# A change to a kernel

A Trainium2 kernel in Tile for eight cores. Each change is traced through the code before it is run; then its result is given, and at the end why.

## The inputs

From the reference program:

~~~python
kernel_name = 'mk_perceiver_d1_seqx_r4_db39cf'
~~~

The reference program's inputs, by name, type and shape, before any split over the cores:

~~~text
x: bfloat16 [1, 256, 1024]
ctx_4096: bfloat16 [1, 4096, 1024]
L0_xattn_Wq: bfloat16 [1024, 4096]
L0_xattn_Wk: bfloat16 [1024, 512]
L0_xattn_Wv: bfloat16 [1024, 512]
L0_xattn_Wo: bfloat16 [4096, 1024]
L0_attn_qkv_w: bfloat16 [12288, 1024]
L0_attn_out_w: bfloat16 [1024, 4096]
L0_attn_gate_w: bfloat16 [4096, 1024]
L0_attn_norm_w: bfloat16 [4096]
L0_ffn_A: bfloat16 [4, 16, 1024]
L0_ffn_B: bfloat16 [4, 1024, 16]
L0_ffn_Wr: bfloat16 [4, 1024]
~~~

## The kernel

This version passes the check below.

~~~python
import math
import numpy as np
import ml_dtypes
import concourse.bass as bass
from concourse import mybir
BF = mybir.dt.bfloat16
F32 = mybir.dt.float32
ACT = mybir.ActivationFunctionType
ALU = mybir.AluOpType
CORES = ("core_a", "core_b", "hbm")
def input_shard_spec():
    return {
        "ctx_4096": (None, CORES, None),
        "L0_xattn_Wq": (None, CORES),
        "L0_xattn_Wo": (CORES, None),
        "L0_attn_qkv_w": (CORES, None),
        "L0_attn_out_w": (None, CORES),
        "L0_attn_gate_w": (CORES, None),
        "L0_attn_norm_w": (CORES,),
    }
def _decay_table():
    H = 32
    base = 1.0 / 2.0 ** (8.0 / H)
    factor = 1.0 - 1 / (32 - 1 + 1e-05) + 1e-05
    slope = base ** (np.arange(H) + 1.0) * factor
    f = np.arange(256)
    diff = f[None, :] - np.arange(128)[:, None]
    d = 0.125 * np.where(diff >= 0, np.exp(-slope[:, None, None] * np.maximum(diff, 0)), 0.0)
    d = d.reshape(8, 4, 128, 2, 128).transpose(0, 2, 3, 1, 4).reshape(8, 128, 1024)
    return np.ascontiguousarray(d).astype(ml_dtypes.bfloat16)
def kernel(tc, ins, outs):
    nc = tc.nc
    x = ins["x"][0]
    ctx = ins["ctx_4096"][0]
    Wq, Wk, Wv, Wo = (ins["L0_xattn_" + n] for n in ("Wq", "Wk", "Wv", "Wo"))
    qkv_w, out_w, gate_w, norm_w = (ins["L0_attn_" + n] for n in ("qkv_w", "out_w", "gate_w", "norm_w"))
    A, B, Wr = (ins["L0_ffn_" + n] for n in ("A", "B", "Wr"))
    out = outs[0][0]
    cbf = np.zeros((128, 256), np.float32)
    cbf[:, :128] = np.eye(128)
    cbf[:, 128:] = 1.0
    cst_bf = nc.inline_tensor(cbf.astype(ml_dtypes.bfloat16), name="cst_bf")
    a = np.arange(128)
    cst_m = nc.inline_tensor(((a[:, None] % 16 == a[None, :] % 16) * 0.125).astype(np.float32), name="cst_m")
    cst_d = nc.inline_tensor(_decay_table(), name="cst_d")
    from contextlib import ExitStack
    with ExitStack() as es:
        E = es.enter_context
        pool = E(tc.sbuf_pool(name="main", bufs=1))
        pp = E(tc.sbuf_pool(name="pt", bufs=8))
        sm = E(tc.sbuf_pool(name="small", bufs=1))
        phase = ExitStack()
        bank = [phase.enter_context(tc.psum_pool(name="pa", bufs=8))]
        def T(name, shape, dt=BF, p=None, tag=None):
            return (p or pool).tile(shape, dt, name=name, tag=tag or name)
        def PT():
            return bank[0].tile([128, 1024], BF, name="t", tag="t")
        def PF():
            return bank[0].tile([128, 512], F32, name="t", tag="t")
        E(tc.manual_schedule(engines={mybir.EngineType.PE, mybir.EngineType.Activation, mybir.EngineType.DVE, mybir.EngineType.Pool}))
        pid = nc.gpsimd.partition_id()
        cb = T("cb", [128, 256])
        xs = T("xs", [128, 2, 1024], tag="xs")
        cx = T("cx", [128, 4, 1024])
        wk = T("wk", [128, 8, 512])
        wv = T("wv", [128, 8, 512])
        wkg = T("wkg", [128, 8, 128])
        wvg = T("wvg", [128, 8, 128])
        wq = T("wq", [128, 8, 512])
        wo = T("wo", [128, 4, 1024])
        X = [None if j in (0, 1, 3, 4) else T("X%d" % j, [128, 64, 32]) for j in range(8)]
        ow = T("ow", [128, 8, 512])
        nw = T("nw", [128, 4])
        dt_ = T("dt", [128, 2, 4, 128])
        mm = T("mm", [128, 128], F32)
        aw = T("aw", [72, 1024])
        bnat = T("bnat", [128, 8, 64])
        xown = [T("xown%d" % t, [128, 128]) for t in range(2)]
        cr = ctx.rearrange("(p k) c -> p k c", k=4)
        wkr = Wk.rearrange("(k p) n -> p k n", p=128)
        wvr = Wv.rearrange("(k p) n -> p k n", p=128)
        nc.sync.dma_start(out=cx[:, 0, :], in_=cr[:, 0, :])
        nc.scalar.dma_start(out=cb[:], in_=cst_bf[:, :])
        nc.sync.dma_start(out=cx[:, 1, :], in_=cr[:, 1, :])
        nc.scalar.dma_start(out=cx[:, 2, :], in_=cr[:, 2, :])
        nc.sync.dma_start(out=cx[:, 3, :], in_=cr[:, 3, :])
        for i in range(4):
            (nc.scalar, nc.sync)[i % 2].dma_start(out=wk[:, 2 * i : 2 * i + 2, :], in_=wkr[:, 2 * i : 2 * i + 2, :])
        nc.sync.dma_start(out=xs[:], in_=x.rearrange("(t p) c -> p t c", t=2))
        for i in range(2):
            nc.sync.dma_start(out=wv[:, 4 * i : 4 * i + 4, :], in_=wvr[:, 4 * i : 4 * i + 4, :])
        nc.sync.dma_start(out=wq[:], in_=Wq.rearrange("(k p) n -> p k n", p=128))
        warm = sm.tile([128, 1], F32, name="warm")
        nc.vector.memset(warm[:], 0.0)
        wz = T("wz", [128, 512], tag="oS")
        nc.vector.memset(wz[:], 0.0)
        f = PF()
        for _ in range(6):
            nc.tensor.matmul(f[:], lhsT=wz[:, 0:128], rhs=wz[:], start=True, stop=True)
        nc.scalar.activation(out=warm[:], in_=warm[:], func=ACT.Exp)
        g = pid // 2
        gs = nc.gpsimd.snap(g * 128)
        nc.gpsimd.tensor_copy(out=wkg[:], in_=wk[:, :, bass.ds(gs, 128)])
        JS = (2, 0, 1, 3, 4, 5, 6, 7)
        SYNC = mybir.DependencyInfo(mybir.DependencyClass.Sync, mybir.DependencyReason.DATA)
        def late(o, i, after, eng=nc.sync):
            d = eng.dma_start(out=o, in_=i)
            tc.add_manual_dep(d.ins, after.ins.name, SYNC, reason="bulk loads behind the exchanges of K and V")
        def load_x(j, after):
            for J in range(4):
                c = 128 * j + 32 * J
                late(X[j][32 * J : 32 * J + 32, 0:48, :], qkv_w[:, c : c + 32].rearrange("(B a) e -> a B e", a=32), after)
        def loads_after_k(after):
            late(wo[:], Wo.rearrange("(h p) n -> p h n", p=128), after)
            load_x(2, after)
        def loads_after_v(after):
            pid_sp = nc.sync.partition_id()
            late(aw[0:64, :], A.rearrange("e r c -> (e r) c"), after)
            late(aw[64:68, :], Wr[:, :], after)
            late(aw[68:72, :], Wr[:, :], after)
            for j in JS[1:]:
                load_x(j, after)
            for t in range(2):
                late(xown[t][:], x[bass.ds(pid_sp * 16 + 128 * t, 16), :].rearrange("p (j n) -> j p n", j=8), after)
            late(mm[:], cst_m[:, :], after)
            for j in JS:
                for J in range(4):
                    c = 128 * j + 32 * J
                    late(X[j][32 * J : 32 * J + 32, 48:64, :], gate_w[:, c : c + 32].rearrange("(B a) e -> a B e", a=32), after)
            with nc.allow_non_contiguous_dma(reason="512 gains"):
                late(nw[:], norm_w.rearrange("(h p) -> p h", p=128), after)
            late(dt_[:].rearrange("p k h f -> p (k h f)"), cst_d[bass.ds(pid_sp, 1), :, :].rearrange("o p f -> p (o f)"), after)
            owr = out_w.rearrange("(k p) n -> p k n", p=128)
            for k in range(4):
                late(ow[:, 2 * k : 2 * k + 2, :], owr[:, 2 * k : 2 * k + 2, :], after)
            for e in range(4):
                late(bnat[:, :, e * 16 : e * 16 + 16], B[e].rearrange("(k p) r -> p k r", p=128), after)
        ident = cb[:, 0:128]
        ones = cb[:, 128:256]
        mhalf = T("mhalf", [128, 1], F32, sm)
        nc.gpsimd.memset(mhalf[:], -0.5)
        kb = T("kb", [128, 8, 512])
        vb = T("vb", [128, 8, 4, 128])
        kr = T("kr", [128, 8, 512])
        vr = T("vr", [128, 8, 512])
        pair = lambda name, shape, dt=BF, tag=None: [T("%s%d" % (name, t), shape, dt, tag=tag and "%s%d" % (tag, t)) for t in range(2)]
        y1 = pair("y1_", [128, 8, 128], tag="y")
        y1r = pair("y1r", [128, 8, 128])
        ho = pair("ho", [128, 8, 16])
        hT = pair("hT", [128, 8, 8, 16])
        y2 = pair("y2_", [128, 8, 128], tag="y")
        y2r = pair("y2r", [128, 8, 128])
        ss = pair("ss", [128, 8], F32)
        ssr = pair("ssr", [128, 8], F32)
        ex = pair("ex", [128, 72], F32)
        exr = pair("exr", [16, 8, 72], F32)
        fo = pair("fo", [128, 128])
        far = [T("far%d" % k, [128, 8 if k == 0 else 4, 128]) for k in range(3)]
        cc = E(
            tc.collective(
                replica_groups=[list(range(8))],
                shared_outs=[kr[:], vr[:]] + [b[t][:] for b in (y1r, hT, y2r, ssr, exr) for t in range(2)] + [f[:] for f in far],
                sems=15,
            )
        )
        def xchg(k, dst, src, **kw):
            inc = cc.remote_dma_broadcast_einops(dst, src, remote_sem=cc.sems[k], **kw)
            cc.wait_inc(cc.sems[k], inc, acquire=[dst])
        def ln_stats(src, n):
            st = sm.tile([128, 2, 6], F32, name="st%d" % n)
            mv = sm.tile([128, 2], F32, name="mv%d" % n)
            rs = sm.tile([128, 1], F32, name="rs%d" % n)
            for h in range(2):
                nc.vector.bn_stats(out=st[:, h, :], in_=src[:, h * 512 : h * 512 + 512])
            nc.vector.bn_aggr(out=mv[:], in_=st[:].rearrange("p a b -> p (a b)"))
            nc.vector.tensor_scalar(out=rs[:], in0=mv[:, 1:2], scalar1=1e-5, scalar2=None, op0=ALU.add)
            nc.gpsimd.tensor_tensor(out=rs[:], in0=rs[:], in1=mhalf[:], op=ALU.pow)
            return mv, rs
        def ln_apply(src, dst, mv, rs):
            nc.vector.tensor_scalar(out=dst, in0=src, scalar1=mv[:, 0:1], scalar2=rs[:], op0=ALU.subtract, op1=ALU.mult)
        xn = T("xn", [128, 2, 1024], tag="xn")
        xT = T("xT", [128, 8, 2, 128], tag="xT")
        cT = T("cT", [128, 8, 4, 128], tag="cT")
        for k in range(4):
            tp = PT()
            for j in range(8):
                nc.tensor.transpose(tp[:, j * 128 : j * 128 + 128], cx[:, k, j * 128 : j * 128 + 128], ident)
            (nc.scalar.copy if k % 2 else nc.vector.tensor_copy)(out=cT[:, :, k, :], in_=tp[:].rearrange("p (j n) -> p j n", j=8))
        ln = [ln_stats(xs[:, t, :], t) for t in range(2)]
        nc.gpsimd.tensor_copy(out=wvg[:], in_=wv[:, :, bass.ds(gs, 128)])
        ks = [PF() for _ in range(4)]
        def k_mm(gi, j):
            nc.tensor.matmul(ks[gi][:], lhsT=wk[:, j, gi * 128 : gi * 128 + 128], rhs=cT[:, j].rearrange("p k n -> p (k n)"), start=j == 0, stop=j == 7)
        for j in range(4):
            for gi in range(4):
                k_mm(gi, j)
        for gi in range(4):
            for j in range(4, 8):
                k_mm(gi, j)
            nc.vector.tensor_copy(out=kb[:, 2 * gi, :], in_=ks[gi][:])
            nc.scalar.copy(out=kb[:, 2 * gi + 1, :], in_=ks[gi][:])
        xchg(0, kr[:], kb[:], rearrange="R p S f -> S p R f")
        loads_after_k(cc.last_trigger)
        for t in range(2):
            ln_apply(xs[:, t, :], xn[:, t, :], *ln[t])
        vb2 = vb[:].rearrange("p (g u) k d -> p g u k d", u=2)
        def v_rows(k):
            f = PF()
            for j in range(8):
                nc.tensor.matmul(f[:], lhsT=cT[:, j, k, :], rhs=wv[:, j, :], start=j == 0, stop=j == 7)
            fv = f[:].rearrange("p (g d) -> p g d", g=4)
            nc.vector.tensor_copy(out=vb2[:, :, 0, k, :], in_=fv)
            nc.scalar.copy(out=vb2[:, :, 1, k, :], in_=fv)
        for k in range(3):
            v_rows(k)
        for t in range(2):
            tp = PT()
            for j in range(8):
                nc.tensor.transpose(tp[:, j * 128 : j * 128 + 128], xn[:, t, j * 128 : j * 128 + 128], ident)
            (nc.scalar.copy if t % 2 else nc.vector.tensor_copy)(out=xT[:, :, t, :], in_=tp[:].rearrange("p (j n) -> p j n", j=8))
        v_rows(3)
        xchg(1, vr[:], vb[:].rearrange("p s k d -> p s (k d)"), rearrange="R p S f -> S p R f")
        X01 = T("X01", [128, 2, 64, 32], tag="vb")
        X[0:2] = [X01[:, j] for j in range(2)]
        X34 = T("X34", [128, 2, 64, 32], tag="wq")
        X[3:5] = [X34[:, j] for j in range(2)]
        v_sent = cc.last_trigger
        loads_after_v(v_sent)
        qT = T("qT", [128, 2, 4, 128])
        for u in range(2):
            f = PF()
            for h in range(2):
                for j in range(8):
                    nc.tensor.matmul(f[:, h * 256 : h * 256 + 256], lhsT=wq[:, j, (2 * u + h) * 128 : (2 * u + h) * 128 + 128], rhs=xT[:, j].rearrange("p t n -> p (t n)"), start=j == 0, stop=j == 7)
            (nc.scalar.copy, nc.vector.tensor_copy)[u](out=qT[:, :, 2 * u : 2 * u + 2, :].rearrange("p t h n -> p h t n"), in_=f[:].rearrange("p (h t n) -> p h t n", h=2, t=2))
        kl = T("kl", [128, 256])
        vl = T("vl", [128, 256])
        f = PF()
        for j in range(8):
            nc.tensor.matmul(f[:, 0:256], lhsT=wkg[:, j, :], rhs=xT[:, j].rearrange("p t n -> p (t n)"), start=j == 0, stop=j == 7)
        nc.vector.tensor_copy(out=kl[:], in_=f[:, 0:256])
        f = PF()
        for t in range(2):
            for j in range(8):
                nc.tensor.matmul(f[:, t * 128 : t * 128 + 128], lhsT=xT[:, j, t, :], rhs=wvg[:, j, :], start=j == 0, stop=j == 7)
        nc.vector.tensor_copy(out=vl[:], in_=f[:, 0:256])
        ktiles = [(kl, kl[:, t * 128 : t * 128 + 128], vl[:, t * 128 : t * 128 + 128]) for t in range(2)]
        for k in range(4):
            for r in range(8):
                ktiles.append((kr, kr[:, r, k * 128 : k * 128 + 128], vr[:, r, k * 128 : k * 128 + 128]))
        NK = len(ktiles)
        scale = 1.0 / math.sqrt(128.0)
        phase.close()
        phase = ExitStack()
        po = E(tc.psum_pool(name="po", bufs=1, side="right", reuse_waits="tile"))
        bank[0] = E(tc.psum_pool(name="pm", bufs=1, side="right", reuse_waits="tile"))
        ps = phase.enter_context(tc.psum_pool(name="ps", bufs=3, reuse_waits="tile"))
        o = [PF(), po.tile([128, 512], F32, name="o1")]
        pts = []
        acc = pair("acc", [128, 3, 1024])
        NP = NK // 2
        GROUPS = ((nc.vector, (0, 3, 4, 6, 7)), (nc.vector, (9, 10, 12, 13, 15)), (nc.gpsimd, (1, 2, 5, 8, 11, 14)))
        def scores(n):
            t, i = divmod(n, NP)
            s = ps.tile([128, 1024], F32, name="s", tag="s")
            for u in range(2):
                nc.tensor.matmul(s[:, u * 512 : u * 512 + 512], lhsT=ktiles[2 * i + u][1], rhs=qT[:, t].rearrange("p h n -> p (h n)"), start=True, stop=True)
            p = pp.tile([128, 1024], BF, name="p", tag="p")
            nc.scalar.activation(out=p[:], in_=s[:], func=ACT.Exp, scale=scale)
            pts.append(p)
        def sums(n):
            t, i = divmod(n, NP)
            for k, (eng, members) in enumerate(GROUPS):
                if i in members[1:]:
                    first = i == members[1]
                    eng.tensor_add(out=acc[t][:, k, :], in0=pts[t * NP + members[0]][:] if first else acc[t][:, k, :], in1=pts[n][:])
        def av(n):
            t, i = divmod(n, NP)
            for u in range(2):
                nc.tensor.matmul(o[t][:], lhsT=ktiles[2 * i + u][2], rhs=pts[n][:, u * 512 : u * 512 + 512], start=i == 0 and u == 0, stop=i == NP - 1 and u == 1)
        wT = [T("wT%d" % k, [128, 2, 2048], tag=g) for k, g in enumerate(("cx", "cT", "wk", "wv"))]
        def w_cols(j, n0, n1):
            return wT[j // 2][:, j % 2, n0:n1]
        TRANSPOSES = [(j, k) for j in JS for k in range(3)] + [(j, 3) for j in JS]
        nblk = 0
        def blocks(n):
            nonlocal nblk
            for j, k in TRANSPOSES[nblk : nblk + n]:
                nc.vector.transpose(w_cols(j, 512 * k, 512 * k + 512), X[j][:, 16 * k : 16 * k + 16, :].rearrange("p b e -> p (b e)"))
            nblk += n
        def o_block(h, cp):
            tp = PT()
            for j in range(8):
                nc.tensor.transpose(tp[:, j * 128 : j * 128 + 128], ow[:, j, h * 128 : h * 128 + 128], ident)
            cp(out=owT[:, h, :], in_=tp[:])
        ENG = (mybir.EngineType.PE, mybir.EngineType.Activation, mybir.EngineType.DVE, mybir.EngineType.Pool, mybir.EngineType.SP)
        def in_range(sums, n):
            ok = sm.tile([128, 4], F32, name="ok%d" % n)
            okb = sm.tile([128, 1], BF, name="okb%d" % n)
            nc.vector.tensor_scalar(out=ok[:], in0=sums, scalar1=1e-18, scalar2=None, op0=ALU.is_ge)
            nc.vector.scalar_tensor_tensor(out=ok[:], in0=sums, scalar=1e18, in1=ok[:], op0=ALU.is_le, op1=ALU.mult)
            nc.vector.tensor_reduce(out=okb[:], in_=ok[:], axis=mybir.AxisListType.X, op=ALU.min)
            return okb
        def exact(q, dst):
            mx = pp.tile([128, 1024], BF, name="p", tag="p")[:, 0:512]
            sd = T("sd", [128, 3, 512], F32, tag="acc0")
            mb = T("mb", [128, 512], F32, tag="xs")
            mq8 = sm.tile([128, 4], BF, name="mq8", tag="mq8")
            def each(body):
                for t in range(2):
                    body(kl[:, t * 128 : t * 128 + 128], vl[:, t * 128 : t * 128 + 128])
                with tc.For_i(0, 4096, 128) as i:
                    body(kr[:].rearrange("p r f -> p (r f)")[:, bass.ds(i, 128)], vr[:].rearrange("p r f -> p (r f)")[:, bass.ds(i, 128)])
            def score(kap):
                f = PF()
                nc.tensor.matmul(f[:], lhsT=kap, rhs=q, start=True, stop=True)
                return f
            def pass_max(kap, vap):
                nc.vector.tensor_max(out=mx, in0=score(kap)[:], in1=mx)
            def pass_sum(kap, vap):
                nc.vector.tensor_sub(out=sd[:, 0, :], in0=score(kap)[:], in1=mb[:])
                p = pp.tile([128, 1024], BF, name="p", tag="p")
                nc.scalar.activation(out=p[:, 0:512], in_=sd[:, 0, :], func=ACT.Exp, scale=scale)
                for n, w in ((1, vap), (2, ones)):
                    f = PF()
                    nc.tensor.matmul(f[:], lhsT=w, rhs=p[:, 0:512], start=True, stop=True)
                    nc.vector.tensor_add(out=sd[:, n, :], in0=f[:], in1=sd[:, n, :])
            nc.vector.memset(mx, -3.0e38)
            each(pass_max)
            tp = PT()
            for c in range(4):
                nc.tensor.transpose(tp[:, c * 128 : c * 128 + 128], mx[:, c * 128 : c * 128 + 128], ident)
            nc.vector.tensor_reduce(out=mq8[:], in_=tp[:, 0:512].rearrange("p (c k) -> p c k", c=4), axis=mybir.AxisListType.X, op=ALU.max)
            f = PF()
            for c in range(4):
                nc.tensor.matmul(f[:, c * 128 : c * 128 + 128], lhsT=mq8[:, c : c + 1].to_broadcast([128, 128]), rhs=ident, start=True, stop=True)
            nc.vector.tensor_copy(out=mb[:], in_=f[:])
            nc.vector.memset(sd[:, 1:3, :], 0.0)
            each(pass_sum)
            nc.vector.reciprocal(out=sd[:, 2, :], in_=sd[:, 2, :])
            nc.vector.tensor_mul(out=dst, in0=sd[:, 1, :], in1=sd[:, 2, :])
        oS = pair("oS", [128, 512])
        oT = pair("oT", [128, 4, 128])
        rl = [sm.tile([128, 4], F32, name="rl%d" % t) for t in range(2)]
        rb = [sm.tile([128, 4], BF, name="rb%d" % t) for t in range(2)]
        def row_sums(t):
            l = PF()
            srcs = [acc[t][:, k, :] for k in range(3)] + [pts[t * NP + NP - 1][:]]
            for n, src in enumerate(srcs):
                for c in range(8):
                    nc.tensor.matmul(l[:, n * 8 + c : n * 8 + c + 1], lhsT=src[:, c * 128 : c * 128 + 128], rhs=ones[:, 0:1], start=True, stop=True)
            nc.vector.tensor_reduce(out=rl[t][:], in_=l[:, 0:32].rearrange("p (n h) -> p h n", h=4), axis=mybir.AxisListType.X, op=ALU.add)
            with nc.allow_low_precision("weights in bf16"):
                nc.vector.reciprocal(out=rb[t][:], in_=rl[t][:])
            okb[t] = in_range(rl[t][:], t)
        def normalise(t):
            R = PF()
            for h in range(4):
                nc.tensor.matmul(R[:, h * 128 : h * 128 + 128], lhsT=rb[t][:, h : h + 1].to_broadcast([128, 128]), rhs=ident, start=True, stop=True)
            nc.vector.tensor_mul(out=oT[t][:].rearrange("p h n -> p (h n)"), in0=R[:], in1=oS[t][:])
        def guard(t):
            fine = nc.values_load(cnt[t][0:1, 0:1], engines=ENG, min_val=0, max_val=128)
            with tc.If(fine != 128):
                exact(qT[:, t].rearrange("p h n -> p (h n)"), oT[t][:].rearrange("p h n -> p (h n)"))
        def project(lhs, w, y, u, cp):
            cps = cp if isinstance(cp, tuple) else (cp,)
            n = 512 // len(cps)
            for k, c in enumerate(cps):
                f = PF()
                a = u * 512 + k * n
                for h in range(4):
                    nc.tensor.matmul(f[:, 0:n], lhsT=lhs[:, h, :], rhs=w[:, h, a : a + n], start=h == 0, stop=h == 3)
                c(out=y[:, a // 128 : (a + n) // 128, :].rearrange("p j n -> p (j n)"), in_=f[:, 0:n])
        def send_rows(k, y, yr):
            xchg(k, yr[:], y[:], rearrange="R (S p) j n -> S (j p) R n")
        epsr = sm.tile([128, 3], F32, name="epsr")
        nc.gpsimd.memset(epsr[:], 0.0)
        nc.gpsimd.memset(epsr[:, 1:2], 1e-5)
        class Stats:
            def __init__(self, n):
                self.st = sm.tile([128, 6], F32, name="bst%d" % n)
                self.mv = sm.tile([128, 3], F32, name="bmv%d" % n)
                self.mo = sm.tile([128, 3], F32, name="bmo%d" % n)
                self.va = sm.tile([128, 1], F32, name="bva%d" % n)
                self.rs = sm.tile([128, 1], F32, name="brs%d" % n)
                self.mean = self.mo[:, 0:1]
            def parts(self, src):
                mv = self.mv
                nc.vector.bn_stats(out=self.st[:], in_=src)
                nc.vector.bn_aggr(out=mv[:, 0:2], in_=self.st[:])
                nc.vector.scalar_tensor_tensor(out=mv[:, 1:2], in0=mv[:, 0:1], scalar=mv[:, 0:1], in1=mv[:, 1:2], op0=ALU.mult, op1=ALU.add)
                nc.vector.tensor_scalar(out=mv[:, 2:3], in0=mv[:, 0:1], scalar1=-1.0, scalar2=None, op0=ALU.mult)
            def join(self):
                f = PF()
                nc.tensor.matmul(f[:, 0:3], lhsT=mm[:], rhs=epsr[:], start=True, stop=False)
                nc.tensor.matmul(f[:, 0:3], lhsT=mm[:], rhs=self.mv[:], start=False, stop=True)
                nc.vector.tensor_copy(out=self.mo[:], in_=f[:, 0:3])
                nc.vector.scalar_tensor_tensor(out=self.va[:], in0=self.mo[:, 0:1], scalar=self.mo[:, 2:3], in1=self.mo[:, 1:2], op0=ALU.mult, op1=ALU.add)
                nc.gpsimd.tensor_tensor(out=self.rs[:], in0=self.va[:], in1=mhalf[:], op=ALU.pow)
        def sum_sources(yr, extra=None):
            f = PF()
            for r in range(8):
                nc.tensor.matmul(f[:, 0:128], lhsT=ident, rhs=yr[:, r, :], start=r == 0, stop=r == 7 and extra is None)
            if extra is not None:
                nc.tensor.matmul(f[:, 0:128], lhsT=ident, rhs=extra, start=False, stop=True)
            return f
        x1 = pair("x1_", [128, 128], F32)
        h1 = pair("h1_", [128, 128])
        st1 = [Stats(1 + t) for t in range(2)]
        def residual1(t):
            f = sum_sources(y1r[t], xown[t][:])
            nc.vector.tensor_copy(out=x1[t][:], in_=f[:, 0:128])
            st1[t].parts(x1[t][:])
        def rows_norm(t):
            nc.vector.tensor_scalar(out=h1[t][:], in0=x1[t][:], scalar1=st1[t].mean, scalar2=st1[t].rs[:], op0=ALU.subtract, op1=ALU.mult)
        def rows_out(t):
            tp = PT()
            nc.tensor.transpose(tp[:, 0:128], h1[t][:], ident)
            nc.vector.tensor_copy(out=ho[t][:].rearrange("c j p -> c (j p)"), in_=tp[:, 0:128])
            xchg(4 + t, hT[t][:].rearrange("c r j p -> c r (j p)"), ho[t][:].rearrange("c j p -> c (j p)"), repeat="R c f -> S c R f")
        awm = sm.tile([72, 1], F32, name="awm")
        okb = [None, None]
        cnt = [sm.tile([1, 1], mybir.dt.int32, name="cnt%d" % t) for t in range(2)]
        def flag(t):
            f = PF()
            nc.tensor.matmul(f[0:1, 0:1], lhsT=okb[t][:], rhs=ones[:, 0:1], start=True, stop=True)
            nc.vector.tensor_copy(out=cnt[t][:], in_=f[0:1, 0:1])
        HOOKS = {
            19: lambda: nc.scalar.copy(out=oS[0][:], in_=o[0][:]),
            21: lambda: row_sums(0),
            22: lambda: normalise(0),
            23: lambda: flag(0),
            25: lambda: (guard(0), project(oT[0], wo, y1[0], 0, nc.vector.tensor_copy)),
            26: lambda: (project(oT[0], wo, y1[0], 1, nc.vector.tensor_copy), send_rows(2, y1[0], y1r[0])),
            29: lambda: residual1(0),
            31: lambda: st1[0].join(),
            33: lambda: rows_norm(0),
        }
        def center_a():
            nc.vector.tensor_reduce(out=awm[:], in_=aw[:], axis=mybir.AxisListType.X, op=ALU.add)
            nc.vector.tensor_scalar(out=awm[:], in0=awm[:], scalar1=1.0 / 1024, scalar2=None, op0=ALU.mult)
            nc.vector.tensor_scalar(out=aw[:], in0=aw[:], scalar1=awm[:], scalar2=None, op0=ALU.subtract)
        HOOKS[12] = center_a
        BLOCKS = {0: 1, 1: 1, 2: 1} | {n: 1 for n in range(6, 19)} | {n: 1 for n in (19, 20, 25, 26, 27, 28, 30, 32)} | {33: 2}
        for n in range(2 * NP):
            if n in HOOKS:
                HOOKS[n]()
            scores(n)
            if n >= 2:
                av(n - 2)
            if n >= 2:
                sums(n - 2)
            blocks(BLOCKS.get(n, 0))
        sums(2 * NP - 2)
        sums(2 * NP - 1)
        av(2 * NP - 2)
        av(2 * NP - 1)
        phase.close()
        phase = E(ExitStack())
        bank[0] = phase.enter_context(tc.psum_pool(name="pc", bufs=6, reuse_waits="tile"))
        CP = (nc.vector.tensor_copy, nc.scalar.copy)
        hc = T("hc", [128, 2, 8, 128], tag="xn")
        vs = T("vs", [128, 2, 512], tag="wkg")
        gt = pair("gt", [128, 4, 128])
        GT = T("GT", [128, 2, 4, 128], tag="wvg")
        sq = pair("sq", [128, 4, 128], tag="oS")
        qk = T("qk", [128, 2, 4, 2, 128], tag="xT")
        sT = T("sT", [128, 3, 4, 128], tag="acc0")
        nwh = sm.tile([128, 4], F32, name="nwh")
        def proj(t, n0, dst):
            for j in range(8):
                nc.tensor.matmul(dst, lhsT=w_cols(j, n0, n0 + 128), rhs=hT[t][:, :, j, :], start=j == 0, stop=j == 7)
        th = [T("th%d" % i, [128, 512], F32, tag=g) for i, g in enumerate(("wkt", "xs"))]
        turn = [0]
        def silu2(dst, f):
            h = th[turn[0] % 2]
            turn[0] += 1
            nc.scalar.activation(out=h[:], in_=f[:], func=ACT.Tanh, scale=0.5)
            nc.vector.scalar_tensor_tensor(out=dst, in0=h[:], scalar=1.0, in1=f[:], op0=ALU.add, op1=ALU.mult)
        def qk_head(t, h, s):
            for k in range(2):
                c = (h % 2 * 2 + k) * 128
                proj(t, 384 * h + 128 * k, s[:, c : c + 128])
            if h % 2:
                silu2(qk[:, t, h - 1 : h + 1].rearrange("p h k n -> p (h k n)"), s)
        def qk_proj(t, u):
            s = PF()
            for h in (2 * u, 2 * u + 1):
                qk_head(t, h, s)
        def v_proj(t):
            nc.gpsimd.tensor_copy(out=hc[:, t, 4:8, :].rearrange("c j (r i) -> c j r i", r=8), in_=hT[t][:, :, 4:8, :].rearrange("c r j i -> c j r i"))
            nc.vector.tensor_copy(out=hc[:, t, 0:4, :].rearrange("c j (r i) -> c j r i", r=8), in_=hT[t][:, :, 0:4, :].rearrange("c r j i -> c j r i"))
        def v_mm(t):
            f = PF()
            for j in range(8):
                nc.tensor.matmul(f[:], lhsT=hc[:, t, j, :], rhs=w_cols(j, 0, 1536).rearrange("c (h k n) -> c h k n", h=4, k=3)[:, :, 2, :], start=j == 0, stop=j == 7)
            silu2(vs[:, t, :], f)
        gps = [None, None]
        def gates_mm(t, u):
            if u == 0:
                gps[t] = PF()
            for h in (2 * u, 2 * u + 1):
                proj(t, 1536 + 128 * h, gps[t][:, h * 128 : h * 128 + 128])
        def gates(t):
            nc.scalar.activation(out=gt[t][:].rearrange("p h n -> p (h n)"), in_=gps[t][:], func=ACT.Tanh, scale=0.5)
            nc.vector.scalar_tensor_tensor(out=gt[t][:], in0=gt[t][:], scalar=1.0, in1=nwh[:].unsqueeze(2).to_broadcast([128, 4, 128]), op0=ALU.add, op1=ALU.mult)
        def decayed(t, tk):
            f = PF()
            for h in range(4):
                nc.tensor.matmul(f[:, h * 128 : h * 128 + 128], lhsT=qk[:, tk, h, 1, :], rhs=qk[:, t, h, 0, :], start=True, stop=True)
            nc.vector.tensor_mul(out=sT[:, t + tk].rearrange("p h n -> p (h n)"), in0=f[:], in1=dt_[:, t - tk].rearrange("p h n -> p (h n)"))
        def mix(t):
            f = PF()
            for h in range(4):
                for tk in range(t + 1):
                    nc.tensor.matmul(f[:, h * 128 : h * 128 + 128], lhsT=vs[:, tk, h * 128 : h * 128 + 128], rhs=sT[:, t + tk, h, :], start=tk == 0, stop=tk == t)
            nc.vector.tensor_mul(out=GT[:, t].rearrange("p h n -> p (h n)"), in0=f[:], in1=gt[t][:].rearrange("p h n -> p (h n)"))
            nc.scalar.activation(out=sq[t][:].rearrange("p h n -> p (h n)"), in_=f[:], func=ACT.Square)
        def send_ss(t):
            f = PF()
            for h in range(4):
                nc.tensor.matmul(f[:, 0:1], lhsT=sq[t][:, h, :], rhs=ones[:, 0:1], start=h == 0, stop=h == 3)
            nc.vector.tensor_copy(out=ss[t][:], in_=f[:, 0:1].to_broadcast([128, 8]))
            xchg(6 + t, ssr[t][:], ss[t][:], rearrange="R (S p) j -> S (j p) R")
        awT = T("awT", [128, 8, 72])
        w2 = T("w2", [128, 4, 72])
        bT = T("bT", [64, 8, 128])
        def a_transposed():
            tp = PT()
            for j in range(8):
                nc.tensor.transpose(tp[:, j * 72 : j * 72 + 72], aw[:, j * 128 : j * 128 + 128], ident[0:72, 0:72])
            nc.vector.tensor_copy(out=awT[:].rearrange("p j n -> p (j n)"), in_=tp[:, 0 : 8 * 72])
            nc.vector.tensor_scalar(out=awT[:, :, 68:72], in0=awT[:, :, 68:72], scalar1=0.5, scalar2=None, op0=ALU.mult)
        def out_a():
            f = PF()
            for h in range(4):
                for j in range(8):
                    nc.tensor.matmul(f[:, h * 72 : h * 72 + 72], lhsT=ow[:, j, h * 128 : h * 128 + 128], rhs=awT[:, j, :], start=j == 0, stop=j == 7)
            nc.vector.tensor_copy(out=w2[:].rearrange("p h n -> p (h n)"), in_=f[:, 0 : 4 * 72])
        def b_transposed():
            tp = PT()
            for j in range(8):
                nc.tensor.transpose(tp[0:64, j * 128 : j * 128 + 128], bnat[:, j, :], ident)
            nc.scalar.mul(out=bT[:].rearrange("p j n -> p (j n)"), in_=tp[0:64, :], mul=4.0)
        def send_ext(t):
            f = PF()
            for h in range(4):
                nc.tensor.matmul(f[:, 0:72], lhsT=GT[:, t, h, :], rhs=w2[:, h, :], start=h == 0, stop=h == 3)
            nc.vector.tensor_copy(out=ex[t][:], in_=f[:, 0:72])
            xchg(10 + t, exr[t][:], ex[t][:], rearrange="R (S p) n -> S p R n")
        sd1 = [sm.tile([16, 1], F32, name="sd1%d" % t) for t in range(2)]
        xa = pair("xa", [16, 72], F32)
        def own_a(t):
            f = PF()
            for j in range(8):
                nc.tensor.matmul(f[0:16, 0:72], lhsT=ho[t][:, j, :], rhs=awT[:, j, :], start=j == 0, stop=j == 7)
            nc.vector.tensor_mul(out=sd1[t][:], in0=st1[t].va[0:16, :], in1=st1[t].rs[0:16, :])
            nc.vector.tensor_scalar(out=xa[t][:], in0=f[0:16, 0:72], scalar1=sd1[t][:], scalar2=None, op0=ALU.mult)
        rv = [sm.tile([128, 1], F32, name="rv%d" % t) for t in range(2)]
        x2 = pair("x2_", [128, 128], F32)
        st2 = [Stats(3 + t) for t in range(2)]
        z = [sm.tile([16, 76], F32, name="z%d" % t) for t in range(2)]
        ya = [sm.tile([16, 72], F32, name="ya%d" % t) for t in range(2)]
        top = [sm.tile([16, 8], F32, name="top%d" % t) for t in range(2)]
        gd = [sm.tile([16, 4], F32, name="gd%d" % t) for t in range(2)]
        mk = [sm.tile([16, 4], F32, name="mk%d" % t) for t in range(2)]
        mq = [sm.tile([16, 64], F32, name="mq%d" % t) for t in range(2)]
        ge = [sm.tile([16, 4], F32, name="ge%d" % t) for t in range(2)]
        gm = [sm.tile([16, 64], BF, name="gm%d" % t) for t in range(2)]
        Z = [sm.tile([64, 240], BF, name="Z%d" % t) for t in range(2)]
        for t in range(2):
            nc.gpsimd.memset(z[t][:, 72:76], -3.0e38)
            nc.gpsimd.memset(Z[t][:], 0.0)
        def inv_rms(t):
            nc.vector.tensor_reduce(out=rv[t][:], in_=ssr[t][:], axis=mybir.AxisListType.X, op=ALU.add)
            nc.vector.tensor_scalar(out=rv[t][:], in0=rv[t][:], scalar1=1.0 / 4096, scalar2=1e-5, op0=ALU.mult, op1=ALU.add)
            nc.gpsimd.tensor_tensor(out=rv[t][:], in0=rv[t][:], in1=mhalf[:], op=ALU.pow)
        def residual2(t):
            f = sum_sources(y2r[t])
            nc.vector.scalar_tensor_tensor(out=x2[t][:], in0=f[:, 0:128], scalar=rv[t][:], in1=x1[t][:], op0=ALU.mult, op1=ALU.add)
            st2[t].parts(x2[t][:])
        def ext_sum(t):
            nc.vector.tensor_reduce(out=ya[t][:], in_=exr[t][:].rearrange("p r n -> p n r"), axis=mybir.AxisListType.X, op=ALU.add)
        def logits(t):
            nc.vector.scalar_tensor_tensor(out=z[t][:, 0:72], in0=ya[t][:], scalar=rv[t][0:16, :], in1=xa[t][:], op0=ALU.mult, op1=ALU.add)
            nc.vector.max(out=top[t][:], in_=z[t][:, 68:76])
            nc.vector.tensor_scalar(out=gd[t][:], in0=z[t][:, 64:68], scalar1=top[t][:, 0:1], scalar2=top[t][:, 1:2], op0=ALU.subtract, op1=ALU.subtract)
            nc.vector.tensor_scalar(out=mk[t][:], in0=z[t][:, 68:72], scalar1=top[t][:, 1:2], scalar2=0.5, op0=ALU.is_ge, op1=ALU.mult)
            nc.vector.tensor_mul(out=mq[t][:].rearrange("p (e r) -> p e r", e=4), in0=z[t][:, 0:64].rearrange("p (e r) -> p e r", e=4), in1=mk[t][:].unsqueeze(2).to_broadcast([16, 4, 16]))
        def experts_gate(t):
            rs2 = st2[t].rs
            nc.scalar.activation(out=gd[t][:], in_=gd[t][:], func=ACT.Tanh, scale=rs2[0:16, :])
            nc.vector.tensor_scalar(out=ge[t][:], in0=gd[t][:], scalar1=1.0, scalar2=rs2[0:16, :], op0=ALU.add, op1=ALU.mult)
            nc.vector.tensor_mul(out=gm[t][:].rearrange("p (e r) -> p e r", e=4), in0=mq[t][:].rearrange("p (e r) -> p e r", e=4), in1=ge[t][:].unsqueeze(2).to_broadcast([16, 4, 16]))
        def experts_place(t):
            tp = PT()
            nc.tensor.transpose(tp[0:64, 0:16], gm[t][:], ident[0:16, 0:16])
            nc.vector.tensor_copy(out=Z[t][:, 112:128], in_=tp[0:64, 0:16])
        def rows_final(t):
            f = PF()
            for j in range(8):
                nc.tensor.matmul(f[:, 0:128], lhsT=Z[t][:, (7 - j) * 16 : (7 - j) * 16 + 128], rhs=bT[:, j, :], start=j == 0, stop=j == 7)
            nc.vector.tensor_add(out=fo[t][:], in0=f[:, 0:128], in1=x2[t][:])
            if t == 0:
                xchg(12, far[0][:], fo[t][:], repeat="R (j p) n -> S (R p) j n", sizes={"p": 16})
                nc.sync.dma_start(out=out[0:128, :], in_=far[0][:].rearrange("p j n -> p (j n)"))
                return
            for u in range(2):
                xchg(13 + u, far[1 + u][:], fo[t][64 * u : 64 * u + 64], repeat="R (j p) n -> S (R p) j n", sizes={"p": 16})
            for u in range(2):
                nc.sync.dma_start(out=out[128:256, 512 * u : 512 * u + 512], in_=far[1 + u][:].rearrange("p j n -> p (j n)"))
        owT = T("owT", [128, 4, 1024], tag="kb")
        nc.scalar.copy(out=oS[1][:], in_=o[1][:])
        rows_out(0)
        row_sums(1)
        o_block(0, CP[1])
        normalise(1)
        flag(1)
        o_block(1, CP[1])
        guard(1)
        project(oT[1], wo, y1[1], 0, CP[0])
        project(oT[1], wo, y1[1], 1, CP)
        send_rows(3, y1[1], y1r[1])
        nc.vector.tensor_scalar(out=nwh[:], in0=nw[:], scalar1=0.5, scalar2=None, op0=ALU.mult)
        v_proj(0)
        qk_proj(0, 0)
        blocks(28 - nblk)
        v_mm(0)
        a_transposed()
        residual1(1)
        qk_proj(0, 1)
        blocks(2)
        o_block(2, CP[1])
        st1[1].join()
        o_block(3, CP[1])
        decayed(0, 0)
        rows_norm(1)
        blocks(2)
        gates_mm(0, 0)
        rows_out(1)
        gates_mm(0, 1)
        gates(0)
        out_a()
        mix(0)
        own_a(0)
        project(GT[:, 0], owT, y2[0], 0, CP[0])
        send_ss(0)
        send_ext(0)
        project(GT[:, 0], owT, y2[0], 1, CP[1])
        send_rows(8, y2[0], y2r[0])
        v_proj(1)
        qk_proj(1, 0)
        inv_rms(0)
        qk_proj(1, 1)
        ext_sum(0)
        v_mm(1)
        residual2(0)
        decayed(1, 0)
        decayed(1, 1)
        gates_mm(1, 0)
        st2[0].join()
        logits(0)
        gates_mm(1, 1)
        gates(1)
        own_a(1)
        experts_gate(0)
        mix(1)
        b_transposed()
        send_ext(1)
        project(GT[:, 1], owT, y2[1], 0, CP[1])
        send_ss(1)
        project(GT[:, 1], owT, y2[1], 1, CP)
        send_rows(9, y2[1], y2r[1])
        experts_place(0)
        rows_final(0)
        inv_rms(1)
        ext_sum(1)
        residual2(1)
        st2[1].join()
        logits(1)
        experts_gate(1)
        experts_place(1)
        rows_final(1)
~~~

## The check

Each version is built for the chip and then run in the instruction-level simulator with its race detector on. The run must end, and the outputs must be finite and agree with the reference within bounds. A version can fail by a data race, a semaphore race, a deadlock, NaN or inf, wrong values, a read of memory that it has not written, or a refusal by the build. The simulator fills memory that was never written with NaN and refuses most reads of bytes that still belong to an earlier tile. Tile gives a tile its slot at its first write; tiles of one tag take their slots in the order in which the code first writes them, while other ready work may be reordered; a deadlock over slots is found when the kernel is built.

## Change 1, to the kernel above

~~~diff
--- before.py
+++ after.py
@@ -259,7 +259,10 @@
         pts = []
         acc = pair("acc", [128, 3, 1024])
         NP = NK // 2
-        GROUPS = ((nc.vector, (0, 3, 4, 6, 7)), (nc.vector, (9, 10, 12, 13, 15)), (nc.gpsimd, (1, 2, 5, 8, 11, 14)))
+        GROUPS = (
+            ((nc.vector, (0, 3, 5, 7)), (nc.vector, (9, 11, 13, 15)), (nc.gpsimd, (1, 2, 4, 6, 8, 10, 12, 14))),
+            ((nc.vector, (0, 3, 5, 7)), (nc.vector, (8, 9, 11, 13, 15)), (nc.gpsimd, (1, 2, 4, 6, 10, 12, 14))),
+        )
         def scores(n):
             t, i = divmod(n, NP)
             s = ps.tile([128, 1024], F32, name="s", tag="s")
@@ -270,7 +273,7 @@
             pts.append(p)
         def sums(n):
             t, i = divmod(n, NP)
-            for k, (eng, members) in enumerate(GROUPS):
+            for k, (eng, members) in enumerate(GROUPS[t]):
                 if i in members[1:]:
                     first = i == members[1]
                     eng.tensor_add(out=acc[t][:, k, :], in0=pts[t * NP + members[0]][:] if first else acc[t][:, k, :], in1=pts[n][:])
@@ -441,7 +444,7 @@
             nc.vector.tensor_scalar(out=awm[:], in0=awm[:], scalar1=1.0 / 1024, scalar2=None, op0=ALU.mult)
             nc.vector.tensor_scalar(out=aw[:], in0=aw[:], scalar1=awm[:], scalar2=None, op0=ALU.subtract)
         HOOKS[12] = center_a
-        BLOCKS = {0: 1, 1: 1, 2: 1} | {n: 1 for n in range(6, 19)} | {n: 1 for n in (19, 20, 25, 26, 27, 28, 30, 32)} | {33: 2}
+        BLOCKS = {n: 1 for n in (0, 1, 2, *range(6, 35))} | {19: 2, 20: 2, 21: 0, 22: 0, 24: 0, 29: 0, 31: 0, 33: 0}
         for n in range(2 * NP):
             if n in HOOKS:
                 HOOKS[n]()
@@ -481,12 +484,15 @@
             for k in range(2):
                 c = (h % 2 * 2 + k) * 128
                 proj(t, 384 * h + 128 * k, s[:, c : c + 128])
-            if h % 2:
-                silu2(qk[:, t, h - 1 : h + 1].rearrange("p h k n -> p (h k n)"), s)
-        def qk_proj(t, u):
+        def qk_mm(t, u):
             s = PF()
             for h in (2 * u, 2 * u + 1):
                 qk_head(t, h, s)
+            return s
+        def qk_act(t, u, s):
+            silu2(qk[:, t, 2 * u : 2 * u + 2].rearrange("p h k n -> p (h k n)"), s)
+        def qk_proj(t, u):
+            qk_act(t, u, qk_mm(t, u))
         def v_proj(t):
             nc.gpsimd.tensor_copy(out=hc[:, t, 4:8, :].rearrange("c j (r i) -> c j r i", r=8), in_=hT[t][:, :, 4:8, :].rearrange("c r j i -> c j r i"))
             nc.vector.tensor_copy(out=hc[:, t, 0:4, :].rearrange("c j (r i) -> c j r i", r=8), in_=hT[t][:, :, 0:4, :].rearrange("c r j i -> c j r i"))
@@ -617,25 +623,25 @@
         normalise(1)
         flag(1)
         o_block(1, CP[1])
+        s0 = qk_mm(0, 0)
         guard(1)
+        blocks(2)
         project(oT[1], wo, y1[1], 0, CP[0])
         project(oT[1], wo, y1[1], 1, CP)
         send_rows(3, y1[1], y1r[1])
         nc.vector.tensor_scalar(out=nwh[:], in0=nw[:], scalar1=0.5, scalar2=None, op0=ALU.mult)
         v_proj(0)
-        qk_proj(0, 0)
-        blocks(28 - nblk)
+        qk_act(0, 0, s0)
+        blocks(32 - nblk)
+        qk_proj(0, 1)
         v_mm(0)
         a_transposed()
         residual1(1)
-        qk_proj(0, 1)
-        blocks(2)
         o_block(2, CP[1])
         st1[1].join()
         o_block(3, CP[1])
         decayed(0, 0)
         rows_norm(1)
-        blocks(2)
         gates_mm(0, 0)
         rows_out(1)
         gates_mm(0, 1)
~~~

### Trace

1. Hunks in order.
   - `GROUPS` becomes one triple per query tile t. It touches `acc[t]`, the `p` tiles (8 slots), DVE and Pool.
   - `sums` indexes `GROUPS[t]`.
   - `BLOCKS` gets a new table, which moves the DVE transposes into the `wT` tiles.
   - `qk_proj` splits into `qk_mm` (PE, one PSUM tile of tag `t`) and `qk_act` (ACT, then DVE).
   - In the tail, `s0 = qk_mm(0, 0)` goes before `guard(1)` and `blocks(2)` after it. `qk_act(0, 0, s0)` and `blocks(32 - nblk)` follow `v_proj(0)`. `qk_proj(0, 1)` moves ahead of `v_mm(0)`, and the two later `blocks(2)` are gone.

2. Does every key pair enter the softmax sum once? NK = 2 + 32 = 34, so NP = 17 and i runs 0..16.
   - For t=0: {0,3,5,7}, {9,11,13,15} and {1,2,4,6,8,10,12,14} cover 0..15 once.
   - For t=1: {0,3,5,7}, {8,9,11,13,15} and {1,2,4,6,10,12,14} cover 0..15 once.
   - i=16 enters through `pts[t * NP + NP - 1]` in `row_sums`.

   The first write of each slice comes at `members[1]`: 3, 11 and 2 for t=0; 3, 9 and 2 for t=1. It takes `pts[...members[0]]` as in0, so no slice of `acc` is read unwritten.

3. Do the `p` tiles outlive 8 slots? The longest hold is tile 9 of t=0, which is read by `sums(11)` at n=13. Tiles 9..13 at most are then live, five of them.
   - Tile 0 is held to n=5: tiles 0..5 at most, six.
   - Tile 16 is read by `row_sums(0)` at hook 21, before `scores(21)`: tiles 16..20, with 17 (i=0) still waiting for i=3.
   - At hook 25, `guard(0)` finds 23 and 24 unsummed. It adds `mx` and its own `p` tiles, which stays within eight.

   Pool now has seven adds for t=0 and six for t=1. They read bf16 SBUF tiles only, which Pool may do. A slower Pool delays ACT's slot reuse, but none of these adds waits on a later ACT instruction.

4. Precision: the Pool chain grows from six to eight bf16 terms for t=0. A few extra bf16 roundings in about half of a denominator, itself rounded to bf16 in `rb`, move the result by a fraction of a percent at most.

5. Count `BLOCKS`. Keys are 0,1,2 and 6..34, but the loop ends at n=33, so key 34 never runs. Reached: 3 + 28 = 31. 19 and 20 add two, and six keys are zeroed, giving 27. Running totals: 16 after n=18, 18 after 19, 20 after 20, 21 after 23, 22 after 25, 25 after 28, 26 after 30, 27 after 32. Then `blocks(2)` gives 29 and `blocks(32 - nblk)` adds 3, for 32. All of `TRANSPOSES` is done.

6. Are the columns there when read? Entries 0..23 are all (j, k<3), that is columns 0..1535.
   - `qk_mm(0, 0)` reads heads 0 and 1, columns 0..255 and 384..639, with 27 blocks done.
   - `qk_proj(0, 1)` reads 768..1023 and 1152..1407. `v_mm(0)` reads up to 1535.
   - `gates_mm(0, 0)` reads from 1536. That needs the k=3 entries, and the last is emitted by `blocks(32 - nblk)` well before.

   The k=3 transposes taken earlier read `X[j]` rows 48..63, loaded by `late`. Those DMAs hang on the V trigger only, so DVE may stall on them but closes no cycle.

7. `hT[0]` is now first read by PE ahead of the guard, where `v_proj(0)` used to read it first. `rows_out(0)` stands earlier in the tail, and its `xchg` does `cc.wait_inc(cc.sems[k], inc, acquire=[dst])`, so the PE read depends on the arrival. Each core sends `ho[0]` with no need of anything after `qk_mm`, so no cross-core cycle forms.

8. PSUM: `s0` stays live over `guard(1)` and three `project` tiles until `qk_act`. Pool `pc` has 6 slots. Inside the If, `exact` builds 3 `score` tiles, one transpose tile, one broadcast tile and 9 in the sum pass: 14 of the same tag. Could these run out behind `s0`, whose reader stands after the If?
   - Each `score` tile is read by DVE at once, and each tile of `pass_sum` is consumed inside the body. Only a few are live together, and five slots remain.
   - Slots come from a free pool, so a later tile takes any released slot and need not wait for `s0`.
   - A strict rotation would make the sixth tile in the If wait on `qk_act`, a cycle. The allocator's stated behaviour argues against that, but the printed code does not prove it.

9. Contents of `s0`: four accumulation groups at columns 0, 128, 256 and 384 of one bank, each finished before the next starts. The Trainium skill's PSUM page says a `first_mm` clears written-bits and not data, so finished columns stay. ACT and DVE read after all of them. `exact`'s matmuls go to other banks.

10. `qk_act` slice `2 * u : 2 * u + 2` equals the old `h - 1 : h + 1`, and `qk_head` has no other caller. `turn` now gives `th[0]` to qk 0, `th[1]` to qk 1 and `th[0]` to v. `th[1]` shares tag `xs` with `mb` of `guard(1)`, and its first write still comes after that guard. `qk` (tag `xT`) is likewise written after `xT`'s last read. `vs` and `qk` both precede `mix` and `decayed`.

11. Three `project` tiles with `s0` make four of six; `send_rows(3)` needs only those copies. `blocks(2)` sits on DVE between guard and copies and waits on loads alone.

12. Weighed: counts, columns and sums all close. The riskiest access is `s0`, held over the If, with a slot deadlock as the possible failure. Allocation from free slots and the short lives inside `exact` close it. The forecast is a pass.

Verdict before the run: it passes the check (chance of passing: 80 in 100).

### Result

The version deadlocked.

~~~text
concourse.bass_interp.DeadlockException: Deadlock detected!
Tile t_1232 (needed by I-1226, BassTileConditionalBlock from kernel.py::366) is waiting for a slot of tag 't' (without tag= or offset=, a tile's tag is its name) of pool 'pc' (bufs=6); only 1 of that tag's slots is held (by t_1179), but this control-flow block can't start until as many are free as its body uses.
If the tiles on a line above must be live at the same time, raise bufs= for their tag or give some of them another tag.
Core 0, ins I-1313, InstStreamTranspose from kernel.py::292 deadlocked waiting for instruction I-1226, BassTileConditionalBlock from kernel.py::366 to start in instruction I-1313
Core 0, ins I-1314, InstStreamTranspose from kernel.py::292 deadlocked waiting for instruction I-1313, InstStreamTranspose from kernel.py::292 to start in instruction I-1314
Core 0, ins I-1316, InstMatmult from kernel.py::375 deadlocked waiting for instruction I-1312, InstTensorTensor from kernel.py::344 to complete in instruction I-1316
Core 0, ins I-1316, InstMatmult from kernel.py::375 deadlocked waiting for instruction I-1286, InstMatmult from kernel.py::329 to start in instruction I-1316
Core 0, ins I-1316, InstMatmult from kernel.py::375 deadlocked waiting for instruction I-1226, BassTileConditionalBlock from kernel.py::366 to start in instruction I-1316
Core 0, ins I-1316, InstMatmult from kernel.py::375 deadlocked waiting for instruction I-1309, InstMatmult from kernel.py::329 to start in instruction I-1316
Core 0, ins I-1317, InstMatmult from kernel.py::375 deadlocked waiting for instruction I-1312, InstTensorTensor from kernel.py::344 to complete in instruction I-1317
Core 0, ins I-1317, InstMatmult from kernel.py::375 deadlocked waiting for instruction I-1316, InstMatmult from kernel.py::375 to start in instruction I-1317
Core 0, ins I-1317, InstMatmult from kernel.py::375 deadlocked
~~~

## Trying a fix

The first line says that the conditional block I-1226 needs slots of tag `t` in pool `pc`, which has 6, that t_1179 holds one, and that the block starts only when as many are free as its body uses. Here the If is `guard(1)`; `exact` builds 14 tiles of that tag, so its need is likely all six. The change's `s0 = qk_mm(0, 0)` takes one before the If, and its reader `qk_act(0, 0, s0)` stands after it in ACT's and DVE's fixed order. Step 8 weighed the single tiles, not this start condition. The transposes I-1313 and I-1314 and the matmuls queue behind; the message is cut. `po`, `pm` and `pc` fill all eight banks, so `s0` needs a bank outside `pc`. `o1` is free once copied to `oS[1]`, and the early projection stays. `guard(0)` has no such tile.

~~~diff
--- before.py
+++ after.py
@@ -485,6 +485,7 @@
                 c = (h % 2 * 2 + k) * 128
                 proj(t, 384 * h + 128 * k, s[:, c : c + 128])
-        def qk_mm(t, u):
-            s = PF()
+        def qk_mm(t, u, s=None):
+            if s is None:
+                s = PF()
             for h in (2 * u, 2 * u + 1):
                 qk_head(t, h, s)
@@ -624,5 +625,5 @@
         flag(1)
         o_block(1, CP[1])
-        s0 = qk_mm(0, 0)
+        s0 = qk_mm(0, 0, po.tile([128, 512], F32, name="s0", tag="o1"))
         guard(1)
         blocks(2)
~~~

With `s0` in the one slot of tag `o1`, no `pc` tile stays live over `guard(1)`, so all six slots can be free for the body. The new wait is PE on the ACT copy of `o[1]`, which stands first in the tail and closes no cycle. The shape is the same and no PSUM is added. What remains is a second fault hidden by the deadlock, such as the longer Pool sums or the moved transposes; their counts close, so a pass is likely. Chance of passing: 88 in 100.

The patched version passed the check.

The run confirms that moving `s0` off `pc` removes the deadlock and that no second fault was behind it; the patched version was not run on a chip. It does not show the body's exact need, which the try marks as likely six. "The first line says" should read the second, since the first only names the exception. The patch cures the fault for the check and gives up no part of the change.

## Why change 1 failed

The deciding rule is in the message's tile line: a control-flow block starts only when as many slots of a tag are free as its body uses. Five of six did not suffice, so the body's need is six, a figure that the message does not print. In the first kernel, `qk_proj(0, 0)` opened and read its tile after the guard, so nothing of `pc` was held at the If.

On a chip. The build stops while the instructions are being ordered, so no program exists and nothing reaches a chip.

The trace in hindsight. Step 8 asked exactly the right question and leaned to the wrong answer. "Only a few are live together, and five slots remain" assumed that tiles inside the If obtain slots one at a time as the body runs. "A later tile takes any released slot" transferred the free-pool rule of straight-line code to a block that is scheduled as one unit.

The step counted 14 tiles, saw the reader beyond the If, and noted that strict rotation would deadlock. Setting the 14 against `bufs=6`, with one slot held over the If, showed the danger in the printed code. The exact admission rule is stated only by the message.

Step 12 repeated the error by calling the deadlock over `s0` closed. Step 11 said that `blocks(2)` waits on loads alone, but DVE keeps the written order, and the message shows its transpose waiting for the conditional block. Step 6 said that the loads hang on the V trigger only; those of `X[3]` and `X[4]` also need the slot of `wq` (`tag="wq"`), hence the end of its matmuls, and those of `X[0]` and `X[1]` the slot of `vb` (`tag="vb"`), hence the end of the V send's reads. Neither does harm here.

Step 3 used the same live-at-once reasoning for `p` at `guard(0)`. There it holds even under the stricter rule: tiles 23 and 24 are held and the body makes four (`mx` and three in `pass_sum`), six of eight. Tile 9 is not the longest hold, as that step says: it is kept from n=9 to n=13, while tile 0 is kept from n=0 to n=5, which does no harm either. The block counts in steps 5 and 6 recount correctly: 27, 29, 32.

To carry over. When a change carries a pool tile across a Tile If, with its reader after the block, count every tile of that tag that the body makes, not only those live together. If that count and the carried tiles together exceed `bufs`, the held slots can keep the block from starting, so give a carried tile another tag or pool, or read it before the block.
